# A change to a kernel

A Trainium2 kernel in Tile. Each change is traced through the code before it is run; then its result is given, and at the end why.

## The inputs

From the reference program:

~~~python
kernel_name = 'mk_adaln_ffn_d4_seqx_r8_c55d27'
~~~

The reference program's inputs, by name, type and shape:

~~~text
x: float32 [64, 32, 512]
itok_B_3_7: int32 [64]
itok_B_2_6: int32 [64]
itok_Bx16_0_63: int32 [64, 16]
itok_B_207_1644: int32 [64]
itok_B_0_30: int32 [64]
L0_cond_weight: float32 [8, 512, 512]
L0_ffn_gate_w: float32 [512, 8]
L0_ffn_up_w: float32 [512, 1024]
L0_ffn_down_w: float32 [1024, 512]
L0_ffn_fc1_w: float32 [512, 256]
L0_ffn_fc2_w: float32 [256, 512]
L0_ffn_expert_w: float32 [256, 256]
L0_ffn_ln_gamma: float32 [512]
L0_ffn_ln_beta: float32 [512]
L1_cond_W_gate: float32 [1376, 512]
L1_cond_W_up: float32 [1376, 512]
L1_cond_W_down: float32 [512, 1376]
L1_cond_A_gate: float32 [1, 16, 16, 512]
L1_cond_B_gate: float32 [1, 16, 1376, 16]
L1_cond_A_up: float32 [1, 16, 16, 512]
L1_cond_B_up: float32 [1, 16, 1376, 16]
L1_cond_A_down: float32 [1, 16, 16, 1376]
L1_cond_B_down: float32 [1, 16, 512, 16]
L1_ffn_W_base: float32 [512, 512]
L1_ffn_b_base: float32 [512]
L1_ffn_W_gate: float32 [8, 512]
L1_ffn_W_thr: float32 [1, 512]
L1_ffn_b_thr: float32 [1]
L1_ffn_A: float32 [8, 16, 512]
L1_ffn_B: float32 [8, 512, 16]
L2_cond_Wq: float32 [4096, 512]
L2_cond_Wk: float32 [1024, 512]
L2_cond_Wv: float32 [1024, 512]
L2_cond_Wo: float32 [512, 4096]
L2_cond_q_norm_w: float32 [128]
L2_cond_k_norm_w: float32 [128]
L2_cond_k_cache: float32 [64, 32, 8, 128]
L2_cond_v_cache: float32 [64, 32, 8, 128]
L2_ffn_W_base: float32 [512, 512]
L2_ffn_b_base: float32 [512]
L2_ffn_W_router: float32 [8, 512]
L2_ffn_A: float32 [8, 16, 512]
L2_ffn_B: float32 [8, 512, 16]
L3_cond_weights: float32 [32, 32, 32]
L3_ffn_W: float32 [512, 512]
L3_ffn_bias: float32 [512]
L3_ffn_A: float32 [16, 16, 512]
L3_ffn_Bf: float32 [16, 512, 16]
L3_ffn_coeffs: float32 [16]
L3_ffn_scales: float32 [16]
~~~

## The kernel

This version passes the check below. Parts that the changes do not touch are left out, as marked.

~~~python
from contextlib import ExitStack, nullcontext
import numpy as np
import concourse.bacc as bacc
import concourse.bass as bass
import concourse.tile as tile
from concourse import mybir
from concourse.bass import ds
from concourse.bass_utils import run_bass_kernel_spmd
from concourse.masks import make_identity
F32 = mybir.dt.float32
I32 = mybir.dt.int32
U32 = mybir.dt.uint32
AF = mybir.ActivationFunctionType
ALU = mybir.AluOpType
AX = mybir.AxisListType
PSUM = bass.MemoryType.PSUM
DRAM = bass.MemoryType.DRAM
P = 128
B, S, D = 64, 32, 512
NT = B * S // P
SEQ = P // S
KC = D // P
F1 = 1376
FC = [(o, min(P, F1 - o)) for o in range(0, F1, P)]
HQ, HK, HD = 32, 8, 128
PAGES, PSIZE, NPP = 64, 32, 16
L = NPP * PSIZE
HALVES = 2
HKP = HK // HALVES
HQP = HQ // HALVES
REP = HQ // HK
NK = L + S
EPS = 1e-6
SCALE = 1.0 / float(np.sqrt(HD))
TWO_PI_HI = 6.28125
TWO_PI_LO = float(2 * np.pi - TWO_PI_HI)
ROUND = 12582912.0
PI_BELOW = 3.1415925
class Common:
    def __init__(self, ctx, tc, a):
        self.tc, self.nc, self.a = tc, tc.nc, a
        self.last_load = None
        pool = ctx.enter_context(tc.tile_pool(name="common", bufs=1))
        self.ident = pool.tile([P, P], F32, name="ident")
        make_identity(self.nc, self.ident)
        self.minus_half = pool.tile([P, 2 * HK], F32, name="minus_half")
        self.nc.gpsimd.memset(self.minus_half, -0.5)
    def load(self, pool, name, shape, src, dtype=F32, **kw):
        t = pool.tile(shape, dtype, name=name, **kw)
        self.nc.sync.dma_start(t, src)
        return t
    def numbers(self, src, n):
        nc = self.nc
        with self.tc.issue_after(self.last_load) if self.last_load else nullcontext():
            _, values = nc.values_load_multi_w_load_instructions(
                src, engines=[mybir.EngineType.SP], min_val=0, max_val=n - 1)
        return values
    def load_by(self, dst, src):
        self.last_load = self.nc.sync.dma_start(dst, src).ins
    def row(self, pool, name):
        src = self.a[name]
        n = src.shape[-1]
        return self.load(pool, name + "_row", [P, n], src.to_broadcast([P, n]))
    def chunks(self, pool, name, k=None):
        src = self.a[name]
        return self.load(pool, name, [P, src.shape[0] // P, src.shape[1]],
                         src.rearrange("(k p) n -> p k n", p=P))
    def transposed(self, psum, tag, src, dst, n=KC):
        nc = self.nc
        pt = psum.tile([P, n, P], F32, tag=tag, name="transposed")
        for c in range(n):
            nc.tensor.transpose(pt[:, c, :], src[:, c * P:(c + 1) * P], self.ident)
        nc.scalar.copy(dst, pt)
    def accumulate(self, out, pairs):
        for i, (lhsT, rhs) in enumerate(pairs):
            self.nc.tensor.matmul(out, lhsT, rhs, start=i == 0, stop=i == len(pairs) - 1)
    def inverse_root(self, t, n):
        self.nc.gpsimd.tensor_tensor(t, t, self.minus_half[:, :n], ALU.pow)
def layer0(c, x_in, x_out):
    tc, nc, a = c.tc, c.nc, c.a
    INT, LAT, NE = 1024, 256, 8
    G = 4
    N = G * P
    with ExitStack() as ctx:
        wp = ctx.enter_context(tc.tile_pool(name="l0_weights", bufs=1))
        xp = ctx.enter_context(tc.tile_pool(name="l0_x", bufs=6))
        sp = ctx.enter_context(tc.tile_pool(name="l0_seq_weights", bufs=4))
        gp = ctx.enter_context(tc.tile_pool(name="l0_group", bufs=2))
        tp = ctx.enter_context(tc.tile_pool(name="l0_tile", bufs=3))
        ps = ctx.enter_context(tc.tile_pool(name="l0_psum", bufs=2, space=PSUM))
        def condition(g):
            yT = gp.tile([P, KC, N], F32, name="yT")
            xs = []
            for t in range(G):
                T = G * g + t
                xt = c.load(xp, "xt", [P, D], x_in(T))
                xs.append(xt)
                xT = tp.tile([P, KC, P], F32, name="xT")
                c.transposed(ps, "tr", xt, xT)
                py = ps.tile([P, D], F32, tag="y", name="py")
                ids = c.numbers(a["ids0"][0:1, SEQ * T:SEQ * (T + 1)], a["cond0T"].shape[0])
                for j in range(SEQ):
                    w = sp.tile([P, KC, D], F32, name="w")
# ... lines 104 to 106 left out
                y = tp.tile([P, D], F32, name="y")
# ... lines 108 to 110 left out
        first = condition(0)
# ... lines 112 to 118 left out
        for g in range(NT // G):
            yT, xs = first if g == 0 else condition(g)
            hT = gp.tile([P, INT // P, N], F32, name="hT", bufs=1)
            for f in range(INT // P):
                ph = ps.tile([P, N], F32, tag="mm", name="ph")
                c.accumulate(ph, [(up[:, k, f * P:(f + 1) * P], yT[:, k, :]) for k in range(KC)])
                r = tp.tile([P, N], F32, name="relu")
                nc.scalar.activation(r, ph, AF.Relu)
                nc.vector.tensor_tensor(hT[:, f, :], r, ph, ALU.mult)
            latT = gp.tile([P, LAT // P, N], F32, name="latT", bufs=1)
            for m in range(LAT // P):
                pl = ps.tile([P, N], F32, tag="mm", name="pl")
                c.accumulate(pl, [(fc1[:, k, m * P:(m + 1) * P], yT[:, k, :]) for k in range(KC)])
                nc.scalar.copy(latT[:, m, :], pl)
            eT = gp.tile([P, LAT // P, N], F32, name="eT", bufs=1)
            for m in range(LAT // P):
                pe = ps.tile([P, N], F32, tag="mm", name="pe")
# ... lines 136 to 138 left out
            for t in range(G):
                T = G * g + t
                q = slice(t * P, (t + 1) * P)
                pg = ps.tile([P, NE], F32, tag="tr", name="pg")
                c.accumulate(pg, [(yT[:, k, q], gate[:, k, :]) for k in range(KC)])
                top = tp.tile([P, 8], F32, name="top")
                nc.vector.max(top, pg)
                r = tp.tile([P, 1], F32, name="routed_by")
                nc.vector.tensor_tensor(r, top[:, 0:1], top[:, 1:2], ALU.add)
                pr = ps.tile([P, D], F32, tag="mm", name="pr")
                c.accumulate(pr, [(eT[:, m, q], fc2[:, m, :]) for m in range(LAT // P)])
                routed = tp.tile([P, D], F32, name="routed")
                nc.scalar.activation(routed, pr, AF.Copy, scale=r)
                pd = ps.tile([P, D], F32, tag="mm", name="pd")
                c.accumulate(pd, [(hT[:, f, q], down[:, f, :]) for f in range(INT // P)])
                z = tp.tile([P, D], F32, name="z")
                nc.vector.tensor_tensor(z, routed, pd, ALU.add)
                stats = tp.tile([P, nc.vector.BN_STATS_DIM], F32, name="stats")
                nc.vector.bn_stats(stats, z)
                mv = tp.tile([P, nc.vector.BN_AGGR_DIM], F32, name="mv")
                nc.vector.bn_aggr(mv, stats)
                rstd = tp.tile([P, 1], F32, name="rstd")
# ... lines 161 to 167 left out
def layer1(c, x_in, x_out):
    tc, nc, a = c.tc, c.nc, c.a
    G = 2
    N = G * P
    NE, R = 8, 16
    NFC = len(FC)
    with ExitStack() as ctx:
        wp = ctx.enter_context(tc.tile_pool(name="l1_weights", bufs=1))
        xp = ctx.enter_context(tc.tile_pool(name="l1_x", bufs=4))
        ap = ctx.enter_context(tc.tile_pool(name="l1_gathered", bufs=2))
        gp = ctx.enter_context(tc.tile_pool(name="l1_group", bufs=1))
        tp = ctx.enter_context(tc.tile_pool(name="l1_tile", bufs=2))
        ps = ctx.enter_context(tc.tile_pool(name="l1_psum", bufs=2, space=PSUM))
        ids = c.load(wp, "ids1", [P, NT // G], a["ids1"], I32)
        p16 = c.load(wp, "p16", [P, 1], a["p16"])
        rows_f = wp.tile([P, NT // G], F32, name="rows_f")
        nc.vector.tensor_copy(rows_f, ids)
        nc.vector.tensor_scalar(rows_f, rows_f, float(R), p16, ALU.mult, ALU.add)
        rows = wp.tile([P, NT // G], I32, name="rows")
        nc.vector.tensor_copy(rows, rows_f)
        own = c.load(wp, "own1", [P, N], a["own1"])
        def gather(name, g):
            t = ap.tile([P, a[name].shape[1]], F32, name=name)
            nc.gpsimd.indirect_dma_start(
                out=t, out_offset=None, in_=a[name],
                in_offset=bass.IndirectOffsetOnAxis(ap=rows[:, g:g + 1], axis=0))
            return t
        def inputs(g):
            xs = [c.load(xp, "xt", [P, D], x_in(G * g + t)) for t in range(G)]
            return xs, {n: gather(n, g) for n in ("Ag1", "Au1", "Bg1", "Bu1", "Ad1", "Bd1")}
        nxt = inputs(0)
        wg, wu = c.chunks(wp, "gate1T"), c.chunks(wp, "up1T")
        wd = wp.tile([P, NFC, D], F32, name="down1T")
# ... lines 201 to 205 left out
        bias = c.row(wp, "bias1")
        nb_thr = c.row(wp, "b_thr1")
        nc.vector.tensor_scalar(nb_thr, nb_thr, -1.0, None, ALU.mult)
        for g in range(NT // G):
            xs, sel = nxt
            xT = gp.tile([P, KC, N], F32, name="xT", bufs=2)
# ... lines 212 to 214 left out
            for n in ("Ag1", "Au1"):
                AT = tp.tile([P, KC, P], F32, name="AT")
                c.transposed(ps, "tr", sel[n], AT)
                pt = ps.tile([P, N], F32, tag="low", name="pt")
                c.accumulate(pt, [(AT[:, k, :], xT[:, k, :]) for k in range(KC)])
                low[n] = tp.tile([P, N], F32, name="low_" + n)
                nc.vector.tensor_tensor(low[n], pt, own, ALU.mult)
            AdT = gp.tile([P, NFC, P], F32, name="AdT")
            for i in range(0, NFC, KC):
                some = FC[i:i + KC]
                pt = ps.tile([P, KC, P], F32, tag="tr", name="pa")
# ... lines 226 to 232 left out
            actT = gp.tile([P, NFC, N], F32, name="actT")
            for f, (o, w) in enumerate(FC):
                pg = ps.tile([P, N], F32, tag="gate", name="pg")
                c.accumulate(pg[:w], [(wg[:, k, o:o + w], xT[:, k, :]) for k in range(KC)]
                             + [(sel["Bg1"][:, o:o + w], low["Ag1"])])
                pu = ps.tile([P, N], F32, tag="up", name="pu")
                c.accumulate(pu[:w], [(wu[:, k, o:o + w], xT[:, k, :]) for k in range(KC)]
                             + [(sel["Bu1"][:, o:o + w], low["Au1"])])
                sg = tp.tile([P, N], F32, name="sg")
# ... lines 242 to 244 left out
            pt = ps.tile([P, N], F32, tag="low", name="pt")
            c.accumulate(pt, [(AdT[:w, f, :], actT[:w, f, :]) for f, (_, w) in enumerate(FC)])
            low_d = tp.tile([P, N], F32, name="low_d")
            nc.vector.tensor_tensor(low_d, pt, own, ALU.mult)
            zT = gp.tile([P, KC, N], F32, name="zT")
            for m in range(KC):
                q = slice(m * P, (m + 1) * P)
                pz = ps.tile([P, N], F32, tag="gate", name="pz")
# ... lines 253 to 257 left out
            for t in range(G):
                q = slice(t * P, (t + 1) * P)
                n_cat = NE * R + NE + 1
                ph = ps.tile([P, n_cat], F32, tag="up", name="ph")
                c.accumulate(ph, [(zT[:, k, q], wcat[:, k, :]) for k in range(KC)])
                h = tp.tile([P, n_cat], F32, name="h")
                nc.scalar.copy(h, ph)
                logits = h[:, NE * R:NE * R + NE]
                nm = tp.tile([P, 1], F32, name="nm")
                nc.vector.tensor_reduce(nm, logits, AX.X, ALU.max, negate=True)
                e = tp.tile([P, NE], F32, name="e")
                den = tp.tile([P, 2], F32, name="den")
# ... lines 270 to 277 left out
                ws = tp.tile([P, 2], F32, name="ws")
# ... lines 279 to 283 left out
                po = ps.tile([P, D], F32, tag="low", name="po")
                mixture(c, tp, ps, po, h, e, lambda k: zT[:, k, q], wbase, wB)
                nc.gpsimd.tensor_tensor(xs[t], xs[t], bias, ALU.add)
                o = tp.tile([P, D], F32, name="o")
                nc.vector.tensor_tensor(o, po, xs[t], ALU.add)
                nc.scalar.dma_start(x_out(G * g + t), o)
def mixture(c, pool, psum, out, h, weights, xT, wbase, wB):
    nc = c.nc
    hw = pool.tile([P, 8, 16], F32, name="hw")
    nc.vector.tensor_tensor(hw, h[:, :P].rearrange("p (e r) -> p e r", e=8),
                            weights.unsqueeze(2).to_broadcast([P, 8, 16]), ALU.mult)
    hwT = pool.tile([P, 1, P], F32, name="hwT")
    c.transposed(psum, "tr", hw.rearrange("p e r -> p (e r)"), hwT, 1)
    c.accumulate(out, [(xT(k), wbase[:, k, :]) for k in range(KC)] + [(hwT[:, 0, :], wB)])
def rotary_tables(c, pool, scratch):
    nc, a = c.nc, c.a
    half = HD // 2
    lens = c.load(scratch, "lens_rows", [P, NT], a["lens_rows"], I32)
    p32 = c.load(scratch, "p32", [P, 1], a["p32"])
    pos = scratch.tile([P, NT], F32, name="pos")
# ... lines 304 to 306 left out
    ang = scratch.tile([P, NT, half], F32, name="ang")
# ... lines 308 to 310 left out
    for name, turn in (("cos", 0.25), ("sin", 0.0)):
        n = scratch.tile([P, NT, half], F32, name="turns")
        nc.vector.tensor_scalar(n, ang, float(1 / (2 * np.pi)), turn, ALU.mult, ALU.add)
        nc.vector.tensor_scalar(n, n, ROUND, -ROUND, ALU.add, ALU.add)
        r = scratch.tile([P, NT, half], F32, name="rest")
        nc.vector.scalar_tensor_tensor(r, n, -TWO_PI_HI, ang, ALU.mult, ALU.add)
        nc.vector.scalar_tensor_tensor(r, n, -TWO_PI_LO, r, ALU.mult, ALU.add)
        nc.vector.tensor_scalar(r, r, float(turn * 2 * np.pi), PI_BELOW, ALU.add, ALU.min)
        nc.vector.tensor_scalar(r, r, -PI_BELOW, None, ALU.max)
        t = pool.tile([P, NT, half], F32, name=name)
        nc.scalar.activation(t, r, AF.Sin)
        tables.append(t)
    return tables
def attention(c, x_in, y_part, y_out):
    tc, nc, a = c.tc, c.nc, c.a
    half = HD // 2
    with ExitStack() as ctx:
        kp = ctx.enter_context(tc.tile_pool(name="l2_const", bufs=1))
        with tc.tile_pool(name="l2_setup", bufs=1) as scratch:
            cos, sin = rotary_tables(c, kp, scratch)
            pages = c.load(scratch, "pages_rows", [P, B * L // P], a["pages_rows"], I32)
            p32 = c.load(scratch, "p32b", [P, 1], a["p32"])
            twice = scratch.tile([P, 1], F32, name="twice")
            nc.vector.tensor_scalar(twice, p32, 2.0, None, ALU.mult)
            rows_f = scratch.tile([P, B * L // P], F32, name="rows_f")
            nc.vector.tensor_copy(rows_f, pages)
            nc.vector.tensor_scalar(rows_f, rows_f, 2.0 * PSIZE, twice, ALU.mult, ALU.add)
            rows = []
            for h in range(HALVES):
                t = kp.tile([P, B * L // P], I32, name=f"v_rows{h}")
                nc.vector.tensor_scalar(t, rows_f, float(h), None, ALU.add)
                rows.append(t)
            lens_i = c.load(scratch, "lens", [P, B], a["lens"].to_broadcast([P, B]), I32)
            lens = kp.tile([P, B], F32, name="lens_f")
            nc.vector.tensor_copy(lens, lens_i)
            norm = {}
            for n in ("q", "k"):
                w = c.row(kp, n + "_norm")
                ws = kp.tile([P, HD], F32, name=n + "_norm_swapped")
                nc.vector.tensor_scalar(ws[:, :half], w[:, half:], -1.0, None, ALU.mult)
                nc.vector.tensor_copy(ws[:, half:], w[:, :half])
                norm[n] = (w.rearrange("p (u f) -> p u f", u=2), ws.rearrange("p (u f) -> p u f", u=2))
        keys = c.load(kp, "keys", [P, NK], a["keys"].to_broadcast([P, NK]))
        wp = ctx.enter_context(tc.tile_pool(name="l2_weights", bufs=1))
        cp = ctx.enter_context(tc.tile_pool(name="l2_cache", bufs=2))
        qp = ctx.enter_context(tc.tile_pool(name="l2_tile", bufs=2))
        wk = ctx.enter_context(tc.tile_pool(name="l2_work", bufs=1))
        ps = ctx.enter_context(tc.tile_pool(name="l2_psum", bufs=2, space=PSUM))
        def cache(h, b):
            kt = cp.tile([P, NPP, HKP * PSIZE], F32, name="kt")
            pages = c.numbers(a["pages"][0:1, b * NPP:(b + 1) * NPP], PAGES)
            for n in range(NPP):
                c.load_by(kt[:, n, :], a["kT"][ds(pages[n], 1), h].rearrange("a d f -> (a d) f"))
            vt = cp.tile([P, L // P, HKP * HD], F32, name="vt")
            for n in range(L // P):
                i = b * (L // P) + n
                nc.gpsimd.indirect_dma_start(
                    out=vt[:, n, :], out_offset=None, in_=a["v_rows"],
                    in_offset=bass.IndirectOffsetOnAxis(ap=rows[h][:, i:i + 1], axis=0))
            return kt.rearrange("p n (g k) -> p n g k", g=HKP), vt
        def rotated(psrc, n_heads, tab):
            src = psrc.rearrange("p (h d) -> p h d", d=HD)[:, :n_heads, :]
            ct, st = tab
            tmp = wk.tile([P, 2 * REP, HD], F32, tag="tmp", name="squares")[:, :n_heads, :]
            nc.scalar.activation(tmp, src, AF.Square)
            rs = qp.tile([P, 2 * REP], F32, tag="rs", name="rs")[:, :n_heads]
            nc.vector.tensor_reduce(rs, tmp, AX.X, ALU.add)
            nc.vector.tensor_scalar(rs, rs, 1.0 / HD, EPS, ALU.mult, ALU.add)
            c.inverse_root(rs, n_heads)
            r = wk.tile([P, 2 * REP, HD], F32, tag="rot", name="rot", bufs=2)[:, :n_heads, :]
            nc.vector.tensor_tensor(r, src, ct.unsqueeze(1).to_broadcast([P, n_heads, HD]), ALU.mult)
            tmp = wk.tile([P, 2 * REP, HD], F32, tag="tmp", name="swapped")[:, :n_heads, :]
            for lo, hi in ((0, half), (half, 0)):
                nc.vector.tensor_tensor(
                    tmp[:, :, lo:lo + half], src[:, :, hi:hi + half],
                    st[:, lo:lo + half].unsqueeze(1).to_broadcast([P, n_heads, half]), ALU.mult)
            nc.gpsimd.tensor_tensor(r, r, tmp, ALU.add)
            nc.gpsimd.tensor_tensor(r, r, rs.unsqueeze(2).to_broadcast([P, n_heads, HD]), ALU.mult)
            return r
        def project(T, w):
            xt = c.load(qp, "xt", [P, D], x_in(T), bufs=1)
            xT = wk.tile([P, KC, P], F32, name="xT")
            c.transposed(ps, "pt", xt, xT)
            tabs = {}
            for n in ("q", "k"):
                ct = qp.tile([P, 2, half], F32, name=n + "_cos")
                st = qp.tile([P, 2, half], F32, name=n + "_sin")
                for t, w_n, f in ((ct, norm[n][0], cos), (st, norm[n][1], sin)):
                    nc.gpsimd.tensor_tensor(
                        t, w_n, f[:, T, :].unsqueeze(1).to_broadcast([P, 2, half]), ALU.mult)
                tabs[n] = tuple(t.rearrange("p u f -> p (u f)") for t in (ct, st))
            qT = qp.tile([P, HKP, SEQ, REP, S], F32, name="qT")
            for g2 in range(HKP // 2):
                pq = ps.tile([P, 2 * D], F32, tag="sc", name="pq")
                for u in range(2):
                    o = (2 * g2 + u) * D
                    c.accumulate(pq[:, u * D:(u + 1) * D],
                                 [(xT[:, k, :], w["q"][:, k, o:o + D]) for k in range(KC)])
                r = rotated(pq, 2 * REP, tabs["q"])
                for u in range(2):
                    g = 2 * g2 + u
                    pt = ps.tile([P, REP, P], F32, tag="pt", name="pqT")
                    for m in range(REP):
                        nc.tensor.transpose(pt[:, m, :], r[:, u * REP + m, :], c.ident)
                    nc.scalar.copy(qT[:, g].rearrange("p j h s -> p h j s"),
                                   pt.rearrange("p h (j s) -> p h j s", j=SEQ))
            pkv = ps.tile([P, 2 * D], F32, tag="sc", name="pkv")
            for u, n in enumerate(("k", "v")):
                c.accumulate(pkv[:, u * D:(u + 1) * D],
                             [(xT[:, k, :], w[n][:, k, :]) for k in range(KC)])
            v = qp.tile([P, HKP * HD], F32, name="v")
            nc.scalar.copy(v, pkv[:, D:])
            r = rotated(pkv, HKP, tabs["k"])
            kT = qp.tile([P, HKP, P], F32, name="kT_own")
            c.transposed(ps, "pt", r.rearrange("p h d -> p (h d)"), kT, HKP)
            return qT, kT, v
        def scores(qkv, kv, j, g, mask):
            qT, kT, _ = qkv
            sc = ps.tile([P, 2 * D], F32, tag="sc", name="sc")
            q = qT[:, g, j].rearrange("p h s -> p (h s)")
            nc.tensor.matmul(sc[:, :L].rearrange("p (n k) -> p n k", n=NPP), q, kv[0][:, :, g, :],
                             start=True, stop=True)
            nc.tensor.matmul(sc[:, L:NK], q, kT[:, g, j * S:(j + 1) * S], start=True, stop=True)
            neg = qp.tile([P, NK], F32, name="neg")
            low = qp.tile([P, 3], F32, name="low")
            nc.vector.tensor_tensor_reduce(neg, sc[:, :NK], mask, -SCALE, 3.0e38, ALU.add, ALU.min,
                                           low[:, 0:1])
            pr = qp.tile([P, NK], F32, name="pr")
            nc.scalar.activation(pr, neg, AF.Exp, bias=low[:, 0:1], scale=-1.0,
                                 accum_out=low[:, 1:2])
            nc.vector.reciprocal(low[:, 2:3], low[:, 1:2])
            nc.vector.tensor_scalar(pr, pr, low[:, 2:3], None, ALU.mult)
            return pr, sc
        def values(qkv, kv, j, g, pr, sc, oT):
            v = qkv[2]
            q = slice(j * S, (j + 1) * S)
            n_c = L // P
            pt = ps.tile([P, n_c, P], F32, tag="pt", name="prT_ps")
            for n in range(n_c):
                nc.tensor.transpose(pt[:, n, :], pr[:, n * P:(n + 1) * P], c.ident)
            nc.tensor.matmul(sc[q, D + P:D + 2 * P], pr[:, L:NK], c.ident, start=True, stop=True)
            prT = qp.tile([P, n_c, P], F32, name="prT")
            nc.scalar.copy(prT, pt)
            own = qp.tile([P, P], F32, name="own_prT")
            nc.vector.tensor_copy(own[q, :], sc[q, D + P:D + 2 * P])
            po = ps.tile([P, D], F32, tag="o", name="po")
            d = slice(g * HD, (g + 1) * HD)
            c.accumulate(po[:, :P], [(kv[1][:, n, d], prT[:, n, :]) for n in range(n_c)]
                         + [(v[q, d], own[q, :])])
            nc.vector.tensor_copy(oT[:, g * REP:(g + 1) * REP, q],
                                  po[:, :P].rearrange("p (h s) -> p h s", h=REP))
        def output(h, T, oT, w):
            po = ps.tile([P, D], F32, tag="o", name="py")
            c.accumulate(po, [(oT[:, n, :], w["o"][:, n, :]) for n in range(HQP)])
            y = qp.tile([P, D], F32, name="y", bufs=1)
            if h == 0:
                nc.vector.tensor_copy(y, po)
            else:
                before = c.load(qp, "y_before", [P, D], y_part(T), bufs=1)
                nc.vector.tensor_tensor(y, po, before, ALU.add)
            nc.scalar.dma_start(y_part(T) if h == 0 else y_out(T), y)
        for h in range(HALVES):
            w = {}
            for n, heads in (("q", HQP), ("k", HKP), ("v", HKP)):
                w[n] = c.load(wp, "w" + n, [P, KC, heads * HD],
                              a[f"W{n}T"][:, h * heads * HD:(h + 1) * heads * HD]
                              .rearrange("(k p) n -> p k n", p=P))
            w["o"] = c.load(wp, "wo", [P, HQP, D],
                            a["WoT"][h * HQP * HD:(h + 1) * HQP * HD].rearrange("(n p) o -> p n o", p=P))
            qkvs, kvs, masks = {0: project(0, w)}, {0: cache(h, 0)}, {}
            outs, waiting = {}, None
            def finish(T, j, g, pr, sc):
                if T not in outs:
                    outs[T] = wk.tile([P, HQP, P], F32, name="oT")
                values(qkvs[T], kvs[SEQ * T + j], j, g, pr, sc, outs[T])
                if (j, g) == (SEQ - 1, HKP - 1):
                    output(h, T, outs.pop(T), w)
                    del qkvs[T]
            for T in range(NT):
                for j in range(SEQ):
                    b = SEQ * T + j
                    masks[b] = qp.tile([P, NK], F32, name="mask")
                    nc.vector.tensor_scalar(masks[b], keys, lens[:, b:b + 1], -1e30,
                                            ALU.is_ge, ALU.mult)
                    for g in range(HKP):
                        pr, sc = scores(qkvs[T], kvs[b], j, g, masks[b])
                        if waiting:
                            finish(*waiting)
                        waiting = (T, j, g, pr, sc)
                        if g == 0:
                            kvs.pop(b - 1, None)
                            if b + 1 < B:
                                kvs[b + 1] = cache(h, b + 1)
                        if (j, g) == (SEQ // 2, 0) and T + 1 < NT:
                            qkvs[T + 1] = project(T + 1, w)
            finish(*waiting)
def tail(c, x_in, y_in, x_out):
    tc, nc, a = c.tc, c.nc, c.a
    NE, R, E3 = 8, 16, 16
    with ExitStack() as ctx:
        wp = ctx.enter_context(tc.tile_pool(name="l3_weights", bufs=1))
        tp = ctx.enter_context(tc.tile_pool(name="l3_tile", bufs=3))
        ps = ctx.enter_context(tc.tile_pool(name="l3_psum", bufs=2, space=PSUM))
        wcat, wbase = c.chunks(wp, "cat2"), c.chunks(wp, "base2T")
        wB = c.load(wp, "B2", [P, D], a["B2"])
        bias2, bias3 = c.row(wp, "bias2"), c.row(wp, "bias3")
        w3, A3, B3 = c.chunks(wp, "W3T"), c.chunks(wp, "A3T"), c.chunks(wp, "B3")
        by = c.load(wp, "coeffs3", [P, 2], a["coeffs3"])
        scales = c.load(wp, "scales3", [P, 2], a["scales3"])
        nc.vector.tensor_tensor(by, by, scales, ALU.mult)
        iota8 = c.load(wp, "iota8", [P, NE], a["iota8"].to_broadcast([P, NE]))
        ids = c.load(wp, "ids3", [P, NT], a["ids3"], I32)
        p32 = c.load(wp, "p32", [P, 1], a["p32"])
        rows_f = wp.tile([P, NT], F32, name="rows_f")
        nc.vector.tensor_copy(rows_f, ids)
        nc.vector.tensor_scalar(rows_f, rows_f, float(S), p32, ALU.mult, ALU.add)
        rows = wp.tile([P, NT], I32, name="rows")
        nc.vector.tensor_copy(rows, rows_f)
        own = c.load(wp, "own3", [P, SEQ], a["own3"])
        for T in range(NT):
            y = c.load(tp, "y", [P, D], y_in(T))
            x = c.load(tp, "x", [P, D], x_in(T))
            sel = tp.tile([P, S], F32, name="sel")
# ... lines 534 to 536 left out
            yT = tp.tile([P, KC, P], F32, name="yT")
            c.transposed(ps, "tr", y, yT)
            ph = ps.tile([P, NE * R + NE], F32, tag="h", name="ph")
            c.accumulate(ph, [(yT[:, k, :], wcat[:, k, :]) for k in range(KC)])
            h = tp.tile([P, NE * R + NE], F32, name="h")
            nc.scalar.copy(h, ph)
            logits = h[:, NE * R:]
            top = tp.tile([P, 8], F32, name="top")
            nc.vector.max(top, logits)
            at = tp.tile([P, 8], U32, name="at")
            nc.vector.max_index(at, top, logits)
            at_f = tp.tile([P, 8], F32, name="at_f")
            nc.vector.tensor_copy(at_f, at)
            d = tp.tile([P, 3], F32, name="d")
# ... lines 551 to 556 left out
            e = tp.tile([P, 2, NE], F32, name="e")
# ... lines 558 to 561 left out
            po = ps.tile([P, D], F32, tag="o", name="po")
            mixture(c, tp, ps, po, h, e[:, 0, :], lambda k: yT[:, k, :], wbase, wB)
            nc.gpsimd.tensor_tensor(x, x, bias2, ALU.add)
            x3 = tp.tile([P, D], F32, name="x3")
            nc.vector.tensor_tensor(x3, po, x, ALU.add)
            mix = tp.tile([P, SEQ, S], F32, name="mix")
            nc.vector.tensor_tensor(mix, sel.unsqueeze(1).to_broadcast([P, SEQ, S]),
                                    own.unsqueeze(2).to_broadcast([P, SEQ, S]), ALU.mult)
            pz = ps.tile([P, KC, P], F32, tag="tr", name="pz")
# ... lines 571 to 573 left out
            zT = tp.tile([P, KC, P], F32, name="zT")
            nc.scalar.copy(zT, pz)
            hT = tp.tile([P, 2, P], F32, name="hT")
            for n in range(2):
                p3 = ps.tile([P, P], F32, tag="h", name="p3")
                c.accumulate(p3, [(A3[:, k, n * P:(n + 1) * P], zT[:, k, :]) for k in range(KC)])
                nc.vector.tensor_scalar(hT[:, n, :], p3, by[:, n:n + 1], None, ALU.mult)
            po = ps.tile([P, D], F32, tag="o", name="po3")
# ... lines 582 to 584 left out
            o = tp.tile([P, D], F32, name="out")
            nc.vector.tensor_tensor(o, po, x3, ALU.add)
            nc.scalar.dma_start(x_out(T), o)
def emit(tc, a, layers=(0, 1, 2)):
    with ExitStack() as ctx:
        c = Common(ctx, tc, a)
        dram = ctx.enter_context(tc.tile_pool(name="scratch", bufs=1, space=DRAM))
        def scratch(name):
            tiles = [dram.tile([P, D], F32, name=f"{name}_{t}") for t in range(NT)]
            return lambda t: tiles[t]
        def rows(name):
            return lambda t: a[name][t * P:(t + 1) * P, :]
# ... lines 597 to 608 left out
def laid_out(i):
    T = np.transpose
    p = np.arange(P)
    f32 = np.float32
    def low_rank(b):
        return T(b, (0, 2, 1)).reshape(-1, b.shape[1])
    def per_row(ids, n):
        return T(np.repeat(ids, n).reshape(-1, P))
    i = {k: np.asarray(v) for k, v in i.items()}
    pages = i["itok_Bx16_0_63"]
    lens = i["itok_B_207_1644"]
# ... lines 620 to 660 left out
def launch(inputs, layers=(0, 1, 2)):
    arrays = laid_out(inputs)
    nc = bacc.Bacc("TRN2", target_bir_lowering=False, num_devices=1)
    a = {k: nc.dram_tensor(f"in_{k}", v.shape, mybir.dt.from_np(v.dtype), kind="ExternalInput").ap()
         for k, v in arrays.items()}
    a["out"] = nc.dram_tensor("out_0", (B * S, D), F32, kind="ExternalOutput").ap()
    with tile.TileContext(nc) as tc:
        emit(tc, a, layers)
    r = run_bass_kernel_spmd(nc, [{f"in_{k}": v for k, v in arrays.items()}], core_ids=[0])
    return r.results[0]["out_0"].reshape(B, S, D)
def kernel(**inputs):
    return launch(inputs)
~~~

## The check

Each version is built for the chip and then run in the instruction-level simulator with its race detector on. The run must end, and the outputs must be finite and agree with the reference within bounds. A version can fail by a data race, a semaphore race, a deadlock, NaN or inf, wrong values, a read of memory that it has not written, or a refusal by the build. The simulator fills memory that was never written with NaN and refuses most reads of bytes that still belong to an earlier tile. Tile gives a tile its slot at its first write; tiles of one tag take their slots in the order in which the code first writes them, while other ready work may be reordered; a deadlock over slots is found when the kernel is built.

## Change 1, to the kernel above

~~~diff
--- before.py
+++ after.py
@@ -1,4 +1,5 @@
 from contextlib import ExitStack, nullcontext
+from functools import partial
 import numpy as np
 import concourse.bacc as bacc
 import concourse.bass as bass
@@ -40,11 +41,19 @@
     def __init__(self, ctx, tc, a):
         self.tc, self.nc, self.a = tc, tc.nc, a
         self.last_load = None
+        self.last_pe = None
         pool = ctx.enter_context(tc.tile_pool(name="common", bufs=1))
         self.ident = pool.tile([P, P], F32, name="ident")
         make_identity(self.nc, self.ident)
         self.minus_half = pool.tile([P, 2 * HK], F32, name="minus_half")
         self.nc.gpsimd.memset(self.minus_half, -0.5)
+    def on_pe(self, ins):
+        if self.last_pe is not None:
+            self.tc.add_manual_dep(
+                ins.ins, self.last_pe,
+                mybir.DependencyInfo(mybir.DependencyClass.NoSync, mybir.DependencyReason.DATA),
+                reason="order on TensorE")
+        self.last_pe = ins.ins.name
     def load(self, pool, name, shape, src, dtype=F32, **kw):
         t = pool.tile(shape, dtype, name=name, **kw)
         self.nc.sync.dma_start(t, src)
@@ -324,6 +333,7 @@
 def attention(c, x_in, y_part, y_out):
     tc, nc, a = c.tc, c.nc, c.a
     half = HD // 2
+    n_c = L // P + 1
     with ExitStack() as ctx:
         kp = ctx.enter_context(tc.tile_pool(name="l2_const", bufs=1))
         with tc.tile_pool(name="l2_setup", bufs=1) as scratch:
@@ -351,159 +361,254 @@
                 nc.vector.tensor_copy(ws[:, half:], w[:, :half])
                 norm[n] = (w.rearrange("p (u f) -> p u f", u=2), ws.rearrange("p (u f) -> p u f", u=2))
         keys = c.load(kp, "keys", [P, NK], a["keys"].to_broadcast([P, NK]))
+        prs = [kp.tile([P, n_c * P], F32, name=f"pr{i}") for i in range(3)]
+        vts = [kp.tile([P, n_c, HKP * HD], F32, name=f"vt{i}") for i in range(2)]
+        for t in prs:
+            nc.gpsimd.memset(t[:, NK:], 0.0)
+        for t in vts:
+            nc.gpsimd.memset(t[:, n_c - 1, :], 0.0)
         wp = ctx.enter_context(tc.tile_pool(name="l2_weights", bufs=1))
         cp = ctx.enter_context(tc.tile_pool(name="l2_cache", bufs=2))
         qp = ctx.enter_context(tc.tile_pool(name="l2_tile", bufs=2))
         wk = ctx.enter_context(tc.tile_pool(name="l2_work", bufs=1))
-        ps = ctx.enter_context(tc.tile_pool(name="l2_psum", bufs=2, space=PSUM))
-        def cache(h, b):
-            kt = cp.tile([P, NPP, HKP * PSIZE], F32, name="kt")
+        ps = ctx.enter_context(tc.tile_pool(name="l2_psum", bufs=1, space=PSUM))
+        def transposes(tag, name, pieces):
+            pt = ps.tile([P, len(pieces), P], F32, tag=tag, name=name)
+            for m, piece in enumerate(pieces):
+                c.on_pe(nc.tensor.transpose(pt[:, m, :], piece, c.ident))
+            return pt
+        def part(out, pairs, first, last):
+            for i, (lhsT, rhs) in enumerate(pairs):
+                c.on_pe(nc.tensor.matmul(out, lhsT, rhs, start=first and i == 0,
+                                         stop=last and i == len(pairs) - 1))
+        kts = {}
+        def load_keys(h, b):
+            kt = cp.tile([P, NPP + 1, HKP * PSIZE], F32, name="kt")
             pages = c.numbers(a["pages"][0:1, b * NPP:(b + 1) * NPP], PAGES)
             for n in range(NPP):
                 c.load_by(kt[:, n, :], a["kT"][ds(pages[n], 1), h].rearrange("a d f -> (a d) f"))
-            vt = cp.tile([P, L // P, HKP * HD], F32, name="vt")
+            kts[h, b] = kt
+        def own_keys(h, b, kT):
+            j = b % SEQ
+            nc.gpsimd.tensor_copy(
+                kts[h, b][:, NPP, :].rearrange("p (g s) -> p g s", g=HKP), kT[:, :, j * S:(j + 1) * S])
+        def load_values(h, b):
             for n in range(L // P):
                 i = b * (L // P) + n
                 nc.gpsimd.indirect_dma_start(
-                    out=vt[:, n, :], out_offset=None, in_=a["v_rows"],
+                    out=vts[b % 2][:, n, :], out_offset=None, in_=a["v_rows"],
                     in_offset=bass.IndirectOffsetOnAxis(ap=rows[h][:, i:i + 1], axis=0))
-            return kt.rearrange("p n (g k) -> p n g k", g=HKP), vt
-        def rotated(psrc, n_heads, tab):
-            src = psrc.rearrange("p (h d) -> p h d", d=HD)[:, :n_heads, :]
-            ct, st = tab
-            tmp = wk.tile([P, 2 * REP, HD], F32, tag="tmp", name="squares")[:, :n_heads, :]
+        def own_values(b, v):
+            j = b % SEQ
+            nc.sync.dma_start(vts[b % 2][:S, n_c - 1, :], v[j * S:(j + 1) * S, :])
+        def squares_and_root(src):
+            tmp = wk.tile([P, REP, HD], F32, name="squares")
             nc.scalar.activation(tmp, src, AF.Square)
-            rs = qp.tile([P, 2 * REP], F32, tag="rs", name="rs")[:, :n_heads]
+            rs = qp.tile([P, REP], F32, name="rs")
             nc.vector.tensor_reduce(rs, tmp, AX.X, ALU.add)
             nc.vector.tensor_scalar(rs, rs, 1.0 / HD, EPS, ALU.mult, ALU.add)
-            c.inverse_root(rs, n_heads)
-            r = wk.tile([P, 2 * REP, HD], F32, tag="rot", name="rot", bufs=2)[:, :n_heads, :]
-            nc.vector.tensor_tensor(r, src, ct.unsqueeze(1).to_broadcast([P, n_heads, HD]), ALU.mult)
-            tmp = wk.tile([P, 2 * REP, HD], F32, tag="tmp", name="swapped")[:, :n_heads, :]
+            c.inverse_root(rs, REP)
+            return rs
+        def rotated(psrc, tab):
+            src = psrc.rearrange("p (h d) -> p h d", d=HD)
+            ct, st = tab
+            rs = squares_and_root(src)
+            r = qp.tile([P, REP, HD], F32, name="rot")
+            nc.vector.tensor_tensor(r, src, ct.unsqueeze(1).to_broadcast([P, REP, HD]), ALU.mult)
+            tmp = wk.tile([P, REP, HD], F32, name="swapped")
             for lo, hi in ((0, half), (half, 0)):
                 nc.vector.tensor_tensor(
                     tmp[:, :, lo:lo + half], src[:, :, hi:hi + half],
-                    st[:, lo:lo + half].unsqueeze(1).to_broadcast([P, n_heads, half]), ALU.mult)
+                    st[:, lo:lo + half].unsqueeze(1).to_broadcast([P, REP, half]), ALU.mult)
             nc.gpsimd.tensor_tensor(r, r, tmp, ALU.add)
-            nc.gpsimd.tensor_tensor(r, r, rs.unsqueeze(2).to_broadcast([P, n_heads, HD]), ALU.mult)
+            nc.gpsimd.tensor_tensor(r, r, rs.unsqueeze(2).to_broadcast([P, REP, HD]), ALU.mult)
             return r
-        def project(T, w):
-            xt = c.load(qp, "xt", [P, D], x_in(T), bufs=1)
-            xT = wk.tile([P, KC, P], F32, name="xT")
-            c.transposed(ps, "pt", xt, xT)
-            tabs = {}
-            for n in ("q", "k"):
-                ct = qp.tile([P, 2, half], F32, name=n + "_cos")
-                st = qp.tile([P, 2, half], F32, name=n + "_sin")
-                for t, w_n, f in ((ct, norm[n][0], cos), (st, norm[n][1], sin)):
-                    nc.gpsimd.tensor_tensor(
-                        t, w_n, f[:, T, :].unsqueeze(1).to_broadcast([P, 2, half]), ALU.mult)
-                tabs[n] = tuple(t.rearrange("p u f -> p (u f)") for t in (ct, st))
-            qT = qp.tile([P, HKP, SEQ, REP, S], F32, name="qT")
-            for g2 in range(HKP // 2):
-                pq = ps.tile([P, 2 * D], F32, tag="sc", name="pq")
-                for u in range(2):
-                    o = (2 * g2 + u) * D
-                    c.accumulate(pq[:, u * D:(u + 1) * D],
-                                 [(xT[:, k, :], w["q"][:, k, o:o + D]) for k in range(KC)])
-                r = rotated(pq, 2 * REP, tabs["q"])
-                for u in range(2):
-                    g = 2 * g2 + u
-                    pt = ps.tile([P, REP, P], F32, tag="pt", name="pqT")
-                    for m in range(REP):
-                        nc.tensor.transpose(pt[:, m, :], r[:, u * REP + m, :], c.ident)
-                    nc.scalar.copy(qT[:, g].rearrange("p j h s -> p h j s"),
+        class Projection:
+            def __init__(self, h, T, w):
+                self.h, self.T, self.w = h, T, w
+                self.r, self.acc = {}, {}
+            def load(self):
+                self.xt = c.load(wk, "xt", [P, D], x_in(self.T))
+                self.tabs = {}
+                for n in ("q", "k"):
+                    ct = qp.tile([P, 2, half], F32, name=n + "_cos")
+                    st = qp.tile([P, 2, half], F32, name=n + "_sin")
+                    for t, w_n, f in ((ct, norm[n][0], cos), (st, norm[n][1], sin)):
+                        nc.gpsimd.tensor_tensor(
+                            t, w_n, f[:, self.T, :].unsqueeze(1).to_broadcast([P, 2, half]), ALU.mult)
+                    self.tabs[n] = tuple(t.rearrange("p u f -> p (u f)") for t in (ct, st))
+            def x(self):
+                pt = transposes("tq", "xT_ps", [self.xt[:, k * P:(k + 1) * P] for k in range(KC)])
+                self.xT = wk.tile([P, KC, P], F32, name="xT")
+                nc.scalar.copy(self.xT, pt)
+                self.qT = qp.tile([P, HKP, SEQ, REP, S], F32, name="qT")
+                self.kT = qp.tile([P, HKP, P], F32, name="kT_own")
+                self.v = qp.tile([P, HKP * HD], F32, name="v")
+            def product(self, what, u):
+                n, g = (what, 0) if what in ("k", "v") else ("q", what)
+                if u == 0:
+                    self.acc[what] = ps.tile([P, D], F32, tag="mm", bufs=2, name=f"p{n}")
+                part(self.acc[what], [(self.xT[:, k, :], self.w[n][:, k, g * D:(g + 1) * D])
+                                      for k in (2 * u, 2 * u + 1)], u == 0, u == 1)
+                if u == 0:
+                    return
+                if what == "v":
+                    nc.scalar.copy(self.v, self.acc[what])
+                else:
+                    self.r[what] = rotated(self.acc[what], self.tabs[n])
+            def turned(self, what):
+                r = self.r.pop(what)
+                pt = transposes("tq", "qkT_ps", [r[:, m, :] for m in range(REP)])
+                if what == "k":
+                    nc.scalar.copy(self.kT, pt)
+                else:
+                    nc.scalar.copy(self.qT[:, what].rearrange("p j h s -> p h j s"),
                                    pt.rearrange("p h (j s) -> p h j s", j=SEQ))
-            pkv = ps.tile([P, 2 * D], F32, tag="sc", name="pkv")
-            for u, n in enumerate(("k", "v")):
-                c.accumulate(pkv[:, u * D:(u + 1) * D],
-                             [(xT[:, k, :], w[n][:, k, :]) for k in range(KC)])
-            v = qp.tile([P, HKP * HD], F32, name="v")
-            nc.scalar.copy(v, pkv[:, D:])
-            r = rotated(pkv, HKP, tabs["k"])
-            kT = qp.tile([P, HKP, P], F32, name="kT_own")
-            c.transposed(ps, "pt", r.rearrange("p h d -> p (h d)"), kT, HKP)
-            return qT, kT, v
-        def scores(qkv, kv, j, g, mask):
-            qT, kT, _ = qkv
-            sc = ps.tile([P, 2 * D], F32, tag="sc", name="sc")
-            q = qT[:, g, j].rearrange("p h s -> p (h s)")
-            nc.tensor.matmul(sc[:, :L].rearrange("p (n k) -> p n k", n=NPP), q, kv[0][:, :, g, :],
-                             start=True, stop=True)
-            nc.tensor.matmul(sc[:, L:NK], q, kT[:, g, j * S:(j + 1) * S], start=True, stop=True)
-            neg = qp.tile([P, NK], F32, name="neg")
-            low = qp.tile([P, 3], F32, name="low")
-            nc.vector.tensor_tensor_reduce(neg, sc[:, :NK], mask, -SCALE, 3.0e38, ALU.add, ALU.min,
-                                           low[:, 0:1])
-            pr = qp.tile([P, NK], F32, name="pr")
-            nc.scalar.activation(pr, neg, AF.Exp, bias=low[:, 0:1], scale=-1.0,
+        class Output:
+            def __init__(self, h, T, oT, w):
+                self.h, self.T, self.oT, self.w = h, T, oT, w
+            def product(self, u):
+                if u == 0:
+                    self.acc = ps.tile([P, D], F32, tag="mm", bufs=2, name="py")
+                    if self.h:
+                        self.before = c.load(wk, "y_before", [P, D], y_part(self.T))
+                part(self.acc, [(self.oT[:, n, :], self.w["o"][:, n, :]) for n in (2 * u, 2 * u + 1)],
+                     u == 0, u == HQP // 2 - 1)
+                if u < HQP // 2 - 1:
+                    return
+                y = wk.tile([P, D], F32, name="y")
+                if self.h == 0:
+                    nc.vector.tensor_copy(y, self.acc)
+                else:
+                    nc.vector.tensor_tensor(y, self.acc, self.before, ALU.add)
+                nc.scalar.dma_start((y_out if self.h else y_part)(self.T), y)
+        masks = {}
+        def scores(i, p, h, b, g):
+            if g == 0:
+                masks[h, b] = qp.tile([P, NK], F32, name="mask")
+                nc.vector.tensor_scalar(masks[h, b], keys, lens[:, b:b + 1], -1e30,
+                                        ALU.is_ge, ALU.mult)
+            kt = kts[h, b].rearrange("p n (g k) -> p n g k", g=HKP)
+            sc = ps.tile([P, 2 * D], F32, name="sc")
+            q = p.qT[:, g, b % SEQ].rearrange("p h s -> p (h s)")
+            n1 = (NPP + 2) // 2
+            lo = D - n1 * PSIZE
+            for n, m in ((0, n1), (n1, NPP + 1)):
+                c.on_pe(nc.tensor.matmul(
+                    sc[:, lo + n * PSIZE:lo + m * PSIZE].rearrange("p (n k) -> p n k", k=PSIZE),
+                    q, kt[:, n:m, g, :], start=True, stop=True))
+            pr = prs[i % 3]
+            low = qp.tile([P, 3], F32, name="low", bufs=3)
+            nc.vector.tensor_tensor_reduce(pr[:, :NK], sc[:, lo:lo + NK], masks[h, b], -SCALE, 3.0e38,
+                                           ALU.add, ALU.min, low[:, 0:1])
+            nc.scalar.activation(pr[:, :NK], pr[:, :NK], AF.Exp, bias=low[:, 0:1], scale=-1.0,
                                  accum_out=low[:, 1:2])
             nc.vector.reciprocal(low[:, 2:3], low[:, 1:2])
-            nc.vector.tensor_scalar(pr, pr, low[:, 2:3], None, ALU.mult)
-            return pr, sc
-        def values(qkv, kv, j, g, pr, sc, oT):
-            v = qkv[2]
-            q = slice(j * S, (j + 1) * S)
-            n_c = L // P
-            pt = ps.tile([P, n_c, P], F32, tag="pt", name="prT_ps")
-            for n in range(n_c):
-                nc.tensor.transpose(pt[:, n, :], pr[:, n * P:(n + 1) * P], c.ident)
-            nc.tensor.matmul(sc[q, D + P:D + 2 * P], pr[:, L:NK], c.ident, start=True, stop=True)
-            prT = qp.tile([P, n_c, P], F32, name="prT")
+            nc.vector.tensor_scalar(pr[:, :NK], pr[:, :NK], low[:, 2:3], None, ALU.mult)
+        def turned(i):
+            pr = prs[i % 3]
+            pt = transposes("pt", "prT_ps", [pr[:, n * P:(n + 1) * P] for n in range(n_c)])
+            prT = wk.tile([P, n_c, P], F32, name="prT")
             nc.scalar.copy(prT, pt)
-            own = qp.tile([P, P], F32, name="own_prT")
-            nc.vector.tensor_copy(own[q, :], sc[q, D + P:D + 2 * P])
-            po = ps.tile([P, D], F32, tag="o", name="po")
-            d = slice(g * HD, (g + 1) * HD)
-            c.accumulate(po[:, :P], [(kv[1][:, n, d], prT[:, n, :]) for n in range(n_c)]
-                         + [(v[q, d], own[q, :])])
-            nc.vector.tensor_copy(oT[:, g * REP:(g + 1) * REP, q],
-                                  po[:, :P].rearrange("p (h s) -> p h s", h=REP))
-        def output(h, T, oT, w):
-            po = ps.tile([P, D], F32, tag="o", name="py")
-            c.accumulate(po, [(oT[:, n, :], w["o"][:, n, :]) for n in range(HQP)])
-            y = qp.tile([P, D], F32, name="y", bufs=1)
-            if h == 0:
-                nc.vector.tensor_copy(y, po)
-            else:
-                before = c.load(qp, "y_before", [P, D], y_part(T), bufs=1)
-                nc.vector.tensor_tensor(y, po, before, ALU.add)
-            nc.scalar.dma_start(y_part(T) if h == 0 else y_out(T), y)
-        for h in range(HALVES):
-            w = {}
-            for n, heads in (("q", HQP), ("k", HKP), ("v", HKP)):
-                w[n] = c.load(wp, "w" + n, [P, KC, heads * HD],
-                              a[f"W{n}T"][:, h * heads * HD:(h + 1) * heads * HD]
-                              .rearrange("(k p) n -> p k n", p=P))
-            w["o"] = c.load(wp, "wo", [P, HQP, D],
-                            a["WoT"][h * HQP * HD:(h + 1) * HQP * HD].rearrange("(n p) o -> p n o", p=P))
-            qkvs, kvs, masks = {0: project(0, w)}, {0: cache(h, 0)}, {}
-            outs, waiting = {}, None
-            def finish(T, j, g, pr, sc):
-                if T not in outs:
-                    outs[T] = wk.tile([P, HQP, P], F32, name="oT")
-                values(qkvs[T], kvs[SEQ * T + j], j, g, pr, sc, outs[T])
-                if (j, g) == (SEQ - 1, HKP - 1):
-                    output(h, T, outs.pop(T), w)
-                    del qkvs[T]
-            for T in range(NT):
-                for j in range(SEQ):
-                    b = SEQ * T + j
-                    masks[b] = qp.tile([P, NK], F32, name="mask")
-                    nc.vector.tensor_scalar(masks[b], keys, lens[:, b:b + 1], -1e30,
-                                            ALU.is_ge, ALU.mult)
-                    for g in range(HKP):
-                        pr, sc = scores(qkvs[T], kvs[b], j, g, masks[b])
-                        if waiting:
-                            finish(*waiting)
-                        waiting = (T, j, g, pr, sc)
-                        if g == 0:
-                            kvs.pop(b - 1, None)
-                            if b + 1 < B:
-                                kvs[b + 1] = cache(h, b + 1)
-                        if (j, g) == (SEQ // 2, 0) and T + 1 < NT:
-                            qkvs[T + 1] = project(T + 1, w)
-            finish(*waiting)
+            return prT
+        def values(b, g, prT, oT):
+            po = ps.tile([P, P], F32, name="po")
+            part(po, [(vts[b % 2][:, n, g * HD:(g + 1) * HD], prT[:, n, :]) for n in range(n_c)],
+                 True, True)
+            nc.vector.tensor_copy(oT[:, g * REP:(g + 1) * REP, b % SEQ * S:(b % SEQ + 1) * S],
+                                  po.rearrange("p (h s) -> p h s", h=REP))
+        def weights(h, names):
+            for n in names:
+                heads = HQP if n == "q" else HKP
+                ws[h][n] = wp.tile([P, KC, heads * HD], F32, name="w" + n)
+                for o in range(0, heads * HD, D):
+                    nc.sync.dma_start(
+                        ws[h][n][:, :, o:o + D],
+                        a[f"W{n}T"][:, h * heads * HD + o:h * heads * HD + o + D]
+                        .rearrange("(k p) n -> p k n", p=P))
+        def output_weights(h):
+            ws[h]["o"] = c.load(wp, "wo", [P, HQP, D], a["WoT"][h * HQP * HD:(h + 1) * HQP * HD]
+                                .rearrange("(n p) o -> p n o", p=P))
+        ws = [{} for _ in range(HALVES)]
+        steps = [(h, T) for h in range(HALVES) for T in range(NT)]
+        turns = [(s, j, g) for s in range(len(steps)) for j in range(SEQ) for g in range(HKP)]
+        per = SEQ * HKP
+        GROUPS = tuple(range(HKP))
+        def of(i):
+            s, j, g = turns[i]
+            h, T = steps[s]
+            return s, h, SEQ * T + j, g
+        projections = {s: Projection(h, T, ws[h]) for s, (h, T) in enumerate(steps)}
+        def keys_of(i):
+            if i < len(turns):
+                s, h, b, _ = of(i)
+                load_keys(h, b)
+                own_keys(h, b, projections[s].kT)
+        def values_of(i):
+            if i < len(turns):
+                s, h, b, _ = of(i)
+                load_values(h, b)
+                own_values(b, projections[s].v)
+        def start(i):
+            if i < len(turns):
+                s, h, b, g = of(i)
+                scores(i, projections[s], h, b, g)
+        weights(0, "vkq")
+        p = projections[0]
+        p.load()
+        p.x()
+        for what in ("v", "k") + GROUPS:
+            p.product(what, 0)
+            p.product(what, 1)
+        for what in ("k",) + GROUPS:
+            p.turned(what)
+        projections[1].load()
+        for i in (0, HKP):
+            keys_of(i)
+            values_of(i)
+        output_weights(0)
+        start(0)
+        start(1)
+        oTs = {}
+        for s, (h, T) in enumerate(steps):
+            oTs[s] = qp.tile([P, HQP, P], F32, name="oT")
+            slots = [[] for _ in range(2 * per)]
+            if s + 1 < len(steps):
+                p = projections[s + 1]
+                slots[0].append(p.x)
+                for what, at in zip(("v", "k") + GROUPS,
+                                    ((1, 2), (3, 4), (6, 7), (8, 10), (11, 13), (14, 16))):
+                    for u in range(2):
+                        slots[at[u]].append(partial(p.product, what, u))
+                for what, at in zip(("k",) + GROUPS, (9, 12, 15, 17, 20)):
+                    slots[at].append(partial(p.turned, what))
+            if s + 2 < len(steps):
+                slots[24].append(projections[s + 2].load)
+            if s:
+                out = Output(*steps[s - 1], oTs.pop(s - 1), ws[steps[s - 1][0]])
+                for u, at in enumerate((18, 19, 21, 23, 25, 27, 29, 31)):
+                    slots[at].append(partial(out.product, u))
+            for t in range(per):
+                i = s * per + t
+                _, _, b, g = of(i)
+                prT = turned(i)
+                for f in slots[2 * t]:
+                    f()
+                start(i + 2)
+                if g == 1:
+                    keys_of(i - 1 + 2 * HKP)
+                for f in slots[2 * t + 1]:
+                    f()
+                values(b, g, prT, oTs[s])
+                if g == HKP - 1:
+                    values_of(i - g + 2 * HKP)
+            if s + 2 < len(steps) and steps[s + 2][0] != h:
+                weights(steps[s + 2][0], "vkq")
+            if s and steps[s - 1][0] != h:
+                output_weights(h)
+        out = Output(*steps[-1], oTs.pop(len(steps) - 1), ws[1])
+        for u in range(HQP // 2):
+            out.product(u)
 def tail(c, x_in, y_in, x_out):
     tc, nc, a = c.tc, c.nc, c.a
     NE, R, E3 = 8, 16, 16
~~~

### Trace

1. Hunks in order.
 - The import of `partial`, then `Common.last_pe` and `on_pe`, which gives each attention TensorE instruction a NoSync edge to the one traced before it.
 - `n_c` becomes 5. The constants `prs` (3 x [128, 640]) and `vts` (2 x [128, 5, 512]) are added, with zeroed tails.
 - `ps` goes to `bufs=1` with tags tq, mm (bufs=2), sc, pt and po.
 - `kt` has 17 pages, the last filled by `own_keys`. `own_values` copies V by DMA into chunk 4 of `vts`.
 - `rotated` handles one group of four heads. Its `rot` tile is in `qp` (bufs=2).
 - `Projection` and `Output` are cut into slots. `scores`, `turned` and `values` are pipelined two turns ahead. Weights are loaded per half.

2. PSUM: tq is 4 x 128 x 4 = 2048 B, 1 bank. mm is two tiles of 1 bank. sc is 4096 B, 2 banks. pt is 5 x 512 = 2560 B, padded to 2 banks. po is padded to 1. The sum is 8, exactly the eight banks the Trainium skill gives.

3. SBUF, in bytes per partition.
 - Common: 512 + 64 = 576.
 - `kp`: cos and sin 8192, row indices 2048, lens 256, norms 2048, keys 2176, `prs` 7680, `vts` 20480; sum 42880.
 - `wp`: 32768 + 8192 + 8192 + 32768 = 81920.
 - `cp`: 2 x 8704 = 17408.
 - `qp`: 2 x (mask 2176 + rot 2048 + four tables 2048 + qT 8192 + kT 2048 + v 2048 + oT 8192) = 53504. `rs` and `low` add 64 + 96.
 - `wk`: six tiles of 2048 plus prT 2560 = 14848.
 - Total 211296, against 208 KiB = 212992. It fits with 1696 B to spare, taking the stated approximate usable size.

4. Do the score matmuls cross a bank? `n1 = 9` and `lo = 512 - 288 = 224`. The first writes columns 224:512, the second 512:768. Each stays in one bank, and the reader takes `sc[:, lo:lo + NK]`, 224:768. Closed by `lo = D - n1 * PSIZE`.

5. Is the padded fifth chunk defined? `pr[:, 544:640]` and `vts[...][:, 4, :]` are memset, and DMA fills only 32 partitions of chunk 4. Rows 32:128 are therefore zero on both sides of the product. The zeros are finite and add nothing.

6. Rotating buffers in a middle trip. `kt` for b+2 is written at g == 1, right after `start(i + 2)` has issued the g = 3 scores of b, so two slots suffice. `vts[b % 2]` is refilled at g == 3 after `values`. `pr` at index i + 2 differs modulo 3 from i and i + 1. At j = 2 (t = 9) `keys_of` needs the next step's `kT`, produced at slot 9 (t = 4). The first new `qT` read is at t = 14, after slot 20. These hold.

7. Rotation tiles in the steady loop: `rot` is made at the second halves, k at 4, g0 at 7, g1 at 10, g2 at 13, g3 at 16. It is consumed at 9, 12, 15, 17 and 20. At most two are live at once, which matches bufs=2. The prologue does not use this spacing and needs its own trace.

8. The prologue runs `for what in ("v", "k") + GROUPS:` with both `product` halves, and only after that loop `for what in ("k",) + GROUPS: p.turned(what)`. Each of k, g0, g1, g2 and g3 calls `rotated` and stores its tile in `self.r`. Five `rot` tiles are thus first written before any `turned` in code order. Slots: k takes 0, g0 takes 1, and g1 must wait for k's tile to be released.

9. Who releases k's `rot`? Its last accessors are the transposes in `turned("k")`: `transposes("tq", "qkT_ps", [r[:, m, :] for m in range(REP)])`. Could the scheduler pull them ahead of the later products? Each goes through `on_pe`, whose edge makes it follow the TensorE instruction traced before it. The chain puts these transposes behind the last matmul of `product(3, 1)`. No reordering is left on TensorE. As to direction, `issue_after` describes an edge from the later instruction to the earlier one, which is the argument order used here.

10. Can all the products finish without those transposes? The `mm` tag has two slots: v 0, k 1, g0 0, g1 1, g2 0, and g3 the next one freed.
 - v is freed by `nc.scalar.copy(self.v, ...)`. k is freed once `rotated` has read it, since `rot` slot 0 is free.
 - g0's accumulator takes slot 0, is read into `rot` slot 1, and frees its bank for g2.
 - g1's accumulator sits in slot 1. Its reader `nc.vector.tensor_tensor(r, src, ct..., ALU.mult)` is the first write of the third `rot` tile, and no slot is free. The accumulator stays held.
 - g2's matmuls can run in slot 0.
 - g3's first matmul needs an `mm` slot: g1 still holds one and g2 the other, since g2's own `rot` write comes after g1's in code order.

11. The cycle: the g3 matmul waits for g1's or g2's accumulator to be released. That waits for g1's `r` multiply, which waits for k's `rot` slot. That waits for `turned("k")`, which `on_pe` places after the g3 matmul. None depends on timing or data. Every wait is a slot wait or a recorded order, so no schedule escapes it. Reversing the edges would not help: `on_pe` would then oppose the data order of matmul and transpose, again a cycle.

12. Remaining places. `prT`, `sc`, `po` and `xt` have one slot each, and each is read before its next first write in code. `oT` has two, one for the current step and one for `Output`. At the half boundary, `weights(1, ...)` comes after step 14's projection, and `output_weights(1)` after step 16's `Output` of step 15. These hold. `laid_out`, `emit` and the other partly left-out layers are not altered here, and the finding does not rest on them.

13. Weighing: space is tight but adds up, and the operands traced are legal. The one fault is the prologue's slot cycle, certain on every schedule and met while slots are assigned during the build. The forecast is a deadlock found at build time.

Verdict before the run: it deadlocks (chance of passing: 4 in 100).

### Result

The version deadlocked.

~~~text
DeadlockException: Deadlock detected!
Tile mask_6962 (needed by I-6963, InstTensorScalarPtr from kernel.py::489) is waiting for a slot of tag 'mask' (without tag= or offset=, a tile's tag is its name) of pool 'l2_tile' (bufs=2); all of that tag's slots are held by mask_6371, mask_6641.
Tile q_cos_7346 (needed by I-7348, InstTensorTensor from kernel.py::437) is waiting for a slot of tag 'q_cos' (without tag= or offset=, a tile's tag is its name) of pool 'l2_tile' (bufs=2); all of that tag's slots are held by q_cos_5863, q_cos_6009.
Tile q_sin_7347 (needed by I-7349, InstTensorTensor from kernel.py::437) is waiting for a slot of tag 'q_sin' (without tag= or offset=, a tile's tag is its name) of pool 'l2_tile' (bufs=2); all of that tag's slots are held by q_sin_5864, q_sin_6010.
Tile k_cos_8586 (needed by I-8588, InstTensorTensor from kernel.py::437) is waiting for a slot of tag 'k_cos' (without tag= or offset=, a tile's tag is its name) of pool 'l2_tile' (bufs=2); all of that tag's slots are held by k_cos_6013, k_cos_7350.
Tile k_sin_8587 (needed by I-8589, InstTensorTensor from kernel.py::437) is waiting for a slot of tag 'k_sin' (without tag= or offset=, a tile's tag is its name) of pool 'l2_tile' (bufs=2); all of that tag's slots are held by k_sin_6014, k_sin_7351.
Tile rot_5934 (needed by I-5935, InstTensorTensor from kernel.py::417) is waiting for a slot of tag 'rot' (without tag= or offset=, a tile's tag is its name) of pool 'l2_tile' (bufs=2); all of that tag's slots are held by rot_5898, rot_5916.
Tile pq_5959 (needed by I-5960, InstMatmult from kernel.py::382) is waiting for a slot of tag 'mm' of pool 'l2_psum' (bufs=2); all of that tag's slots are held by pq_5923, pq_5941.
Tile kt_6445 (needed by I-6591, InstDMACopy from kernel.py::68) is waiting for a slot of tag 'kt' (without tag= or offset=, a tile's tag is its name) of pool 'l2_cache' (bufs=2); all of that tag's slots are held by kt_6017, kt_6193.
[cut]
~~~

## Trying a fix

Step 11 found this cycle. rot_5934 is g1's rotation, held off by rot_5898 and rot_5916 of k and g0; pq_5959 is g3's accumulator, held off by pq_5923 (g1) and pq_5941 (g2). The remaining printed waits follow from the stalled chain; the message is cut after kt_6445.

~~~diff
--- before.py
+++ after.py
@@ -561,6 +561,6 @@
             p.product(what, 0)
             p.product(what, 1)
-        for what in ("k",) + GROUPS:
-            p.turned(what)
+            if what != "v":
+                p.turned(what)
         projections[1].load()
         for i in (0, HKP):
~~~

Each prologue `rot` tile is now transposed before the next product, so at most one is live and g1's accumulator is freed before g3. The patch adds no tile, so the PSUM and SBUF sums stand. The steady loop keeps at most two `rot` tiles. `weights(1, ...)` runs after steps 14 and 15; the second load is redundant, but its slots are free. The remaining risk is an error that the build stop hid. Chance of passing: 86 in 100.

The patched version passed the check.

The run confirms that the prologue cycle was the fault and that no second one hid behind it in the check; the patched version was not run on a chip. The patch cures the fault and keeps the pipelining. It gives up one prologue overlap: `on_pe` now holds each next product behind the transposes that wait for the rotation. The repeated `weights(1, ...)` could still be guarded; no run tested that.

## Why change 1 failed

The deciding rule comes from the code: a tile waiting for a slot needs the holder's last reader, and here `on_pe` places that reader behind work that needs the waiting tile's own input bank.

Before the change, `project` transposed each `rot` tile right after `rotated` and before the next product, and no manual order pinned TensorE. The patched lines restore that order of calls and leave `on_pe` in place.

On a chip. The build stops while the instructions are being ordered, so no program exists and nothing reaches a chip.

The trace in hindsight. Steps 8 to 11 decided it, and they hold. Step 1 is loose in one place: only `scores` runs two turns ahead, while `turned` and `values` run in their own turn. The sums recount: 8 PSUM banks, and 211296 B of SBUF, leaving about 1,500 B. The patched version has the same tiles, so its pass shows that they fit. It also shows that the edge direction taken in step 9 builds. Step 12 omits that the condition on `steps[s + 2][0]` holds at both step 14 and step 15, so the half-1 q, k and v weights are loaded twice, harmlessly. The cause rests on no left-out line.

To carry over. When a manual order pins one engine's instructions to trace order, follow every rotating tag through the prologue separately from the steady loop. Where more tiles are first written than the tag has slots before a slot is freed, see whether the last reader that frees the slot is ordered behind work that itself waits, directly or through another tag, for the blocked write. If it is, for every slot of the tag, the build deadlocks; if a slot can still come free, the write only waits.
